# A change to a kernel

A Trainium2 kernel in raw Bass. Each change is traced through the code before it is run; then its result is given, and at the end why.

## The inputs

From the reference program:

~~~python
kernel_name = 'mk_gnn_preln_d4_gnn_r8_9b9afd'
~~~

The reference program's inputs, by name, type and shape:

~~~text
x: float32 [1250, 512]
src: int32 [20000]
dst: int32 [20000]
L0_gnn_W_l: float32 [512, 512]
L0_gnn_b_l: float32 [512]
L0_gnn_W_r: float32 [512, 512]
L0_gnn_gamma: float32 [512]
L0_gnn_beta: float32 [512]
L1_gnn_norm1_g: float32 [512]
L1_gnn_norm1_b: float32 [512]
L1_gnn_norm2_g: float32 [512]
L1_gnn_norm2_b: float32 [512]
L1_gnn_W_conv: float32 [512, 512]
L1_gnn_b_conv: float32 [512]
L1_gnn_Wq: float32 [512, 512]
L1_gnn_Wk: float32 [512, 512]
L1_gnn_Wv: float32 [512, 512]
L1_gnn_Wo: float32 [512, 512]
L1_gnn_proj: float32 [256, 64]
L2_gnn_Ws: float32 [8, 512, 64]
L2_gnn_Wb: float32 [8, 64]
L2_gnn_a_w: float32 [8, 128]
L2_gnn_a_b: float32 [8]
L3_gnn_W: float32 [512, 1536]
~~~

## The kernel

This version passes the check below. Parts that the changes do not touch are left out, as marked.

~~~python
from contextlib import ExitStack
import concourse.bass as bass
from concourse import mybir
ALU = mybir.AluOpType
ACT = mybir.ActivationFunctionType
AX = mybir.AxisListType.X
F32, BF16, F16 = mybir.dt.float32, mybir.dt.bfloat16, mybir.dt.float16
I32, I16 = mybir.dt.int32, mybir.dt.int16
RMAX = bass.bass_isa.ReduceOp.max
N, E, D = 1250, 20000, 512
TILES, ROWS = 10, 125
KD = D // 128
# ... lines 13 to 15 left out
H, DH = 8, 64
# ... lines 17 to 34 left out
QUAD = 4
# ... lines 36 to 51 left out
def gnn_program(nc, a, out, layers=4):
    ctx = ExitStack()
    with ctx:
# ... lines 55 to 62 left out
        cntT = sb("cntT", [128, TILES, N], I16)
# ... lines 64 to 71 left out
        c16 = sb("c16", [128, 2 * H])
# ... lines 73 to 145 left out
        G = 13750
# ... lines 147 to 167 left out
        cntT_16 = [[region(o, [N], F16) for o in base] for base in (
# ... lines 169 to 171 left out
        wv = region(G, [KD, D])
        qf = region(G + 2048, [H, PB * MPERF])
        attn = region(G + 6144, [PB, D])
        attnT = region(G + 7168, [KD, NPERF])
        sq = [region(o, [KD * NPERF]) for o in (G + 11264, G + 12348)]
        kf = region(G + 6144, [H, PB * MPERF])
        qkT = [region(o, [KD * NPERF]) for o in (G + 10240, G + 13372)]
        qfT = [region((G, G + 11264)[h // 4] + PB * NPERF * (h % 4), [PB * NPERF]) for h in range(H)]
        v_perf = region(G + 16800, [PB, H, VA])
        kv_perf = region(5120, [H, PB, VA])
        h_gat = region(G + 6250, [TILES, D])
        ln_hi = region(0, [TILES, N], BF16)
        ln_lo = cntT[:, :, :].bitcast(F16)
        ln_row = [region(o, [N]) for o in (11250, 5000)]
        none_row = [region(12500 + 625 * i, [N], BF16) for i in range(2)]
        v_gat = region(G + 5000, [TILES, H, VA])
        w_gat = region(G + 12700, [KD, H, DH])
        a_rows = region(G + 8750, [H, 2 * DH])
        wb_row = region(G + 16000, [H, DH])
        prod = region(G + 7500, [H, DH])
        ab_row = region(G + 18050, [H])
        tb_rows = region(G + 16800, [N])
        b_bc = [region(G + 1250 * i, [N]) for i in range(2)]
        t_bc = [region(G + 2500 + 1250 * i, [N]) for i in range(2)]
        junk = region(G + 16512, [N], BF16)
        ring = [region(6250 + 1250 * i, [N]) for i in range(RINGS)]
        o_rows = region(12500, [N])
        mask = cnt[:, :, :].bitcast(BF16)
        hT3 = region(5120, [KD, N])
        w_k, w_q, w_v = [region(10120 + 2048 * i, [KD, D]) for i in range(3)]
        k_hi, k_lo, q_hi, q_lo = [region(o, [KD, N], F16) for o in (0, 2500, 21504, 24004)]
        v_pair = region(16384, [TILES, H, 2, DH], F16)
        q_both, k_both, k_rest = [[region(10120 + 1875 * b + 625 * i, [N], F16) for b in range(2)] for i in range(3)]
        o_sum = [region(13870 + 250 * i, [2 * ROWS]) for i in range(2)]
        turned = [region(5120 + 2500 * i, [TILES, 4, ROWS], F16) for i in range(2)]
        row3 = [region(26504 + 1250 * i, [N]) for i in range(ROWS3)]
        log_last = region(AW - N, [N])
        def log_tile(t):
            if t == TILES - 1:
                return log_last
            return (cnt, cntT)[t // HEAD_HALF][:, :, :].rearrange("p t n -> p (t n)").bitcast(F32)[:, N * (t % HEAD_HALF):N * (t % HEAD_HALF) + N]
        psW = [ctx.enter_context(nc.psum_tensor(f"wide{i}", [128, 1536], F32)) for i in range(2)]
        small = ctx.enter_context(nc.psum_tensor("small", [128, 1024], F32))
        psS = [small[:, 0:512], small[:, 512:1024]]
        def shift_ps(h):
            return psW[1][0:3 * TILES, 1024:1024 + ROWS] if h == 0 else small[0:3 * TILES, 384:384 + ROWS]
        turned_a = psW[1][0:ROWS, 0:1024].rearrange("p (b c) -> p b c", b=2)[:, :, 0:4 * ROWS].rearrange("p b (c i) -> p b c i", i=ROWS)
        turned_b = psW[1][0:ROWS, 1024:1024 + 2 * ROWS].rearrange("p (c i) -> p c i", i=ROWS)
        def bank(i):
            if i in (2, 3):
                return psS[i - 2]
            w, b = {0: (1, 0), 1: (1, 1), 4: (0, 2), 5: (0, 0), 6: (0, 1), 7: (1, 2)}[i]
            return psW[w][:, 512 * b:512 * b + 512]
# ... lines 225 to 233 stand in the diff
                "p u (t d) -> p u t d", d=VA)
        names = """ident_set w_gat_in sel_set x_in edges_in vec_in w_in wv_in wo_in edges_f32 edges_turned
# ... lines 236 to 242 stand in the diff
            atT_out o_full  conv_full conv_out wx_full wx_out wa_made c_full
            c_out rows_full rows_out rows_kept cols_turned cols_out gat_w_in ln_made none_made hi_made lo_made2 bb0_in bb1_in
            tb0_in tb1_in max2_made shift_made shift_turned shift_row shift_kept shift_lo_in shift_hi_in masked2
            relu2_made z2_made exp2_made used2 acc2_full acc2_out turned2 ones_set acc_read proj3_full proj3_1 proj3_out v3_full v3_hi v3_out
            stack0_set stack1_set w_maxed w_spread fit_set log_set score3_full score3_read max3_made exp3_made turned3a turned3b
            hi3a hi3b lo3a lo3b pv3_full o3_out folded3 waits_taken var_ready root_out dve_done stored phase_done pool_done""".split()
        S = {n: sem(n) for n in names}
        block = ctx.enter_context(nc.Block())
        class Order:
            def __init__(self, eng, semaphore):
                self.eng, self.sem, self.base, self.n = eng, semaphore, 0, 0
            def __call__(self, ins):
                self.n += 1
                ins.then_inc(self.sem, 1)
                self.eng.wait_ge(self.sem, self.base + self.n)
        def phase_end(eng, n):
            eng.drain().then_inc(S["phase_done"], 1)
            eng.wait_ge(S["phase_done"], 5 * n)
        def after(eng, signal, count):
            if not isinstance(count, int) or count > 0:
                eng.wait_ge(S[signal], count)
        def split_cols(eng, done, dst, rest, src):
            part = [dst[:, i, :] if len(dst.shape) == 3 else dst[:, :, i, :] for i in range(3)]
            done(eng.tensor_copy(part[0], src))
            done(eng.tensor_tensor(rest, src, part[0], ALU.subtract))
            done(eng.tensor_copy(part[1], rest))
            return eng.tensor_tensor(part[2], rest, part[1], ALU.subtract)
        def shift_of(eng, done, h):
            s, w = (lift[0:ROWS, i, :] for i in range(2))
            eng.wait_ge(S["max2_made"], TILES * (h + 1))
            if h == 1:
                eng.wait_ge(S["shift_made"], 1)
            done(eng.tensor_tensor(s, tcol[0:ROWS, h, :], b_max[0:ROWS, h % 2, :], ALU.add))
            done(eng.tensor_scalar(s, s, 0.8, 0.0, ALU.mult, ALU.max))
            done(eng.tensor_scalar(w, b_max[0:ROWS, h % 2, :], -0.2, None, ALU.mult))
            done(eng.tensor_tensor(w, w, s, ALU.subtract))
            if h >= 1:
                eng.wait_ge(S["shift_turned"], h)
            split_cols(eng, done, parts[0:ROWS, :, :], split_rest[0:ROWS, :], w).then_inc(S["shift_made"], 1)
        def has_big_count(eng):
            return eng.value_load(bounds_i[0:1, 3 * TILES:3 * TILES + 1], min_val=0, max_val=1)
        @block.sync
        def _(sp):
            col = "(k p) -> p k"
            sp.dma_start(e_raw[0:GROUPS, 0, :], a["dst"].rearrange("(p e) -> p e", p=GROUPS)).then_inc(S["edges_in"], 16)
            sp.dma_start(e_raw[0:GROUPS, 1, :], a["src"].rearrange("(p e) -> p e", p=GROUPS)).then_inc(S["edges_in"], 16)
            rows = "(k p) n -> p k n"
            sp.dma_start(w_nat[0], a["L0_gnn_W_l"].rearrange(rows, p=128)).then_inc(S["w_in"], 16)
            sp.dma_start(w_nat[1], a["L0_gnn_W_r"].rearrange(rows, p=128)).then_inc(S["w_in"], 16)
            for t in range(0, TILES, 5):
                sp.dma_start(x_nm[0:ROWS, t:t + 5, :], a["x"].rearrange("(t p) f -> p t f", p=ROWS)[:, t:t + 5, :]).then_inc(S["x_in"], 16)
            with nc.allow_non_contiguous_dma(reason="feature vectors as columns, 4 bytes a partition"):
                for i, name in enumerate(["L0_gnn_b_l", "L0_gnn_gamma", "L0_gnn_beta", "L1_gnn_norm1_g",
# ... lines 296 to 313 left out
            sp.dma_start(ab_row, a["L2_gnn_a_b"].partition_broadcast(128)).then_inc(S["gat_w_in"], 16)
            phase_end(sp, 4)
            def sources_in(h):
                sp.dma_start(b_bc[h % 2], rows_kept[H + h, :].partition_broadcast(128)).then_inc(S[f"bb{h % 2}_in"], 16)
            def targets_in(h):
                sp.dma_start(t_bc[h % 2], rows_kept[h, :].partition_broadcast(128)).then_inc(S[f"tb{h % 2}_in"], 16)
            def shift_in(h, signal, lo, hi):
                parts3 = shift_kept[h, :].rearrange("(r i) -> r i", r=3)
                sp.dma_start(ln_hi[ROWS:128, lo:hi, :], parts3.unsqueeze(1).to_broadcast([3, hi - lo, N])).then_inc(S[signal], 16)
            sp.wait_ge(S["rows_out"], 1)
            sp.dma_start(rows_kept, tb_rows[0:2 * H, :]).then_inc(S["rows_kept"], 16)
            sp.wait_ge(S["rows_kept"], 16)
            for h in range(2):
                sources_in(h)
            for h in range(2):
                targets_in(h)
            for h in range(H):
                sp.wait_ge(S["shift_row"], h + 1)
                sp.dma_start(shift_kept[h, :].rearrange("(q c) -> q c", c=ROWS), w_row[:, :]).then_inc(S["shift_kept"], 16)
                sp.wait_ge(S["shift_kept"], 16 * (h + 1))
                if h >= 1:
                    sp.wait_ge(S["masked2"], TILES * (h - 1) + HEAD_HALF)
                shift_in(h, "shift_lo_in", 0, HEAD_HALF)
                if 1 <= h < H - 1:
                    sp.wait_ge(S["relu2_made"], TILES * h)
                    targets_in(h + 1)
                if h + 2 < H:
                    sp.wait_ge(S["max2_made"], TILES * (h + 1))
                    sources_in(h + 2)
                if h >= 1:
                    sp.wait_ge(S["masked2"], TILES * h)
                shift_in(h, "shift_hi_in", HEAD_HALF, TILES)
            phase_end(sp, 5)
            w3 = a["L3_gnn_W"].rearrange(rows, p=128)
            sp.dma_start(w_v, w3[:, :, 2 * D:3 * D]).then_inc(S["w_in"], 16)
            sp.dma_start(w_k, w3[:, :, D:2 * D]).then_inc(S["w_in"], 16)
            sp.dma_start(w_q, w3[:, :, 0:D]).then_inc(S["w_in"], 16)
            def stack(h):
                g, b, own = h // 2, h % 2, slice(DH * (h % 2), DH * (h % 2) + DH)
                for dst, src in ((q_both[b][0:DH, :], q_hi), (q_both[b][DH:128, :], q_lo), (k_both[b][0:DH, :], k_hi),
                                 (k_both[b][DH:128, :], k_hi), (k_rest[b][0:DH, :], k_lo)):
                    sp.dma_start(dst, src[own, g, :]).then_inc(S[f"stack{b}_set"], 16)
            sp.wait_ge(S["proj3_full"], 2 * KD)
            for h in range(H):
                if h < 2:
                    sp.wait_ge(S["proj3_out"], KD + 1)
                elif h % 2 == 0:
                    sp.wait_ge(S["proj3_out"], KD + 1 + h // 2)
                if h >= 2:
                    sp.wait_ge(S["score3_full"], TILES * (h - 1))
                stack(h)
            rows_out = out.rearrange("(t p) f -> p t f", p=ROWS)
            for n, part in ((18, slice(0, D - DH)), (20, slice(D - DH, D))):
                sp.wait_ge(S["acc_read"], H + n)
                sp.dma_start(rows_out[:, :, part], x_nm[0:ROWS, :, part]).then_inc(S["stored"], 16)
            phase_end(sp, 6)
            sp.wait_ge(S["stored"], 32)
# ... lines 371 to 376 stand in the diff
                               pattern=[[-1, 128]], channel_multiplier=1).then_inc(S["ident_set"], 1)
            pool.memset(bar_c[:, :], BARRED).then_inc(S["bars_set"], 1)
            pool.iota(tile_lo, pattern=[[ROWS, TILES]], base=0, **many)
            pool.iota(up_row, pattern=[[1, GROUPS]], base=1, **many)
            done(pool.iota(down_row, pattern=[[-1, GROUPS]], base=GROUPS, **many))
            done(pool.memset(zero_bf[:, :], 0.0))
            pool.iota(iota_h[:, :], pattern=[[1, N]], base=0, **many).then_inc(S["consts_set"], 1)
            pool.memset(keps_c[:, :], KEPS)
            done(pool.memset(half_c[:, :], 0.0))
            for r in range(2):
                pool.memset(half_c[DH * r:DH * r + DH, r:r + 1], 0.5)
            done(pool.memset(sel[:, :, :], 0.0))
            for r in range(3):
                done(pool.affine_select(out=sel[:, :, :], in_=sel[:, :, :], compare_op=ALU.not_equal, fill=1.0, base=-r * TILES,
                                        pattern=[[-1, TILES], [0, 128]], channel_multiplier=1))
            pool.wait_ge(S["ident_set"], 1)
            pool.tensor_copy(ident_bf[:, :], ident[:, :]).then_inc(S["sel_set"], 1)
            pool.memset(hint_c[:, :], HINT)
            done(pool.memset(fold[:, :], 0.0))
            for r in range(2):
                done(pool.affine_select(out=fold[:, :], in_=fold[:, :], compare_op=ALU.not_equal, fill=1.0, base=-r * DH,
                                        pattern=[[-1, DH]], channel_multiplier=1))
            pool.memset(barred_c[:, :], -BARRED)
            done(pool.memset(ident_neg[:, :], 0.0))
            pool.affine_select(out=ident_neg[:, :], in_=ident_neg[:, :], compare_op=ALU.not_equal, fill=-1.0, base=0,
                               pattern=[[-1, 128]], channel_multiplier=1)
            done(pool.affine_select(out=sel_w[:, :], in_=ident_bf[:, :], compare_op=ALU.is_ge, fill=1.0, base=ROWS - 1,
                                    pattern=[[0, 128]], channel_multiplier=-1))
            phase_end(pool, 1)
# ... lines 406 to 411 stand in the diff
                pool.wait_ge(S["uk_max"], H // 2 * (i + 1))
# ... lines 413 to 418 stand in the diff
            for h in range(1, H):
                shift_of(pool, done, h)
            phase_end(pool, 5)
            pool.wait_ge(S["w_maxed"], 1)
            pool.partition_all_reduce(w_all[:, :], w_most[:, :], 128, RMAX).then_inc(S["w_spread"], 1)
            phase_end(pool, 6)
        @block.scalar
        def _(act):
            def copy(dst, src, **k):
                return act.activation(dst, src, ACT.Copy, **k)
            for n in range(2 * KD):
                act.wait_ge(S["w_turned"], n + 1)
                w = (w_a, w_b)[n // KD]
                copy(w[:, n % KD, :], psW[n % 2][:, 512 * (n // 2 % 3):512 * (n // 2 % 3) + 512]).then_inc(S["w_turn_read"], 1)
            def turned_counts(t, r):
                lo, hi = ((0, 4), (4, 8), (8, 10))[r]
                n = 3 * t + r
                act.wait_ge(S["counts_turning"], n + 1)
                src = psS[n % 2][0:ROWS, 0:(hi - lo) * ROWS].rearrange("p (b c) -> p b c", b=hi - lo)
                copy(cntT[0:ROWS, lo:hi, t * ROWS:(t + 1) * ROWS], src).then_inc(S["counts_turn_read"], 1)
            for t in range(TILES):
                if t >= 2:
                    turned_counts(t - 2, 2)
                act.wait_ge(S["tile_counted"], t + 1)
                if t >= 3:
                    act.wait_ge(S["counts_turning"], 3 * (t - 2))
                copy(cnt_f[t % 3][0:ROWS, :], psW[t % 2][0:ROWS, 0:N], accum_out=deg_col[0:ROWS, t:t + 1]).then_inc(S["counts_f32"], 1)
                if t == 0:
                    act.wait_ge(S["bars_set"], 1)
                act.activation(mask[0:ROWS, t, :], psW[t % 2][0:ROWS, 0:N], ACT.Relu, bias=bar_c[0:ROWS, :], scale=-BARRED).then_inc(S["mask_made"], 1)
                for r in range(2 if t >= 1 else 0):
                    turned_counts(t - 1, r)
            for t in (TILES - 2, TILES - 1):
                for r in range(2 if t == TILES - 2 else 0, 3):
                    turned_counts(t, r)
            act.wait_ge(S["deg_turned"], 1)
            copy(row_sb[:, :], psS[1][0:3 * TILES, 0:ROWS]).then_inc(S["deg_row_out"], 1)
            roots = [0]
            def take_root(rows, cols):
                roots[0] += 1
                act.wait_ge(S["var_ready"], roots[0])
                act.activation(root[0:rows, 0:cols], var_eps[0:rows, 0:cols], ACT.Sqrt).then_inc(S["root_out"], 1)
            def scale_y():
                for lo, hi, blocks in ((0, 2, 2), (2, HEAD_HALF, KD), (HEAD_HALF, TILES, KD)):
                    nodes = slice(lo * ROWS, hi * ROWS)
                    for f in range(blocks):
                        act.activation(yT[:, f, nodes], yT[:, f, nodes], ACT.Identity, bias=shf[:, f:f + 1],
                                       scale=scl[:, f:f + 1]).then_inc(S["y_scaled"], 1)
            def upper_part(l, t):
                act.wait_ge(S["h_made"], TILES * l + t + 1)
                act.mul(h_pair[0][0:ROWS, t, :], h32[t % RING][0:ROWS, :], HS).then_inc(S["h1_made"], 1)
            def relu_norm(l, between=None):
                take_root(ROWS, TILES)
                act.wait_ge(S["ln_ready"], l + 1)
                for t in range(TILES):
                    if l < 2 and t >= RING:
                        act.wait_ge(S["h_turned"], TILES * l + t - RING + 1)
                        act.wait_ge(S["h_split"], TILES * l + t - RING + 1)
                        if l == 0:
                            act.wait_ge(S["x_plus_h"], t - RING + 1)
# ... lines 479 to 487 left out
            def widen(l, big):
                for k in range(KD):
                    for j in BY_ACT:
                        n = TILES * (l * KD + k) + j
                        after(act, "cT_used", n - QUAD + 1)
                        copy(cntT_16[l][n % QUAD][0:ROWS, :], cntT[0:ROWS, j, :]).then_inc(S["cT_wide"], 1)
                    with act.If(big > 0):
                        for j in range(TILES):
                            after(act, "lo_used", TILES * (l * KD + k) + j)
                            copy(cntT_16[l][QUAD][0:ROWS, :], cntT[0:ROWS, j, :]).then_inc(S["lo_wide"], 1)
            def log_counts(t):
                own, pair = ln_row[t % 2 if t < TILES - 1 else 0], none_row[t % 2]
                after(act, "lo_made2", t - 1 if t < TILES - 1 else t)
                act.activation(own[0:ROWS, :], cntT[0:ROWS, t, :], ACT.Ln, bias=hint_c[0:ROWS, :]).then_inc(S["ln_made"], 1)
                after(act, "hi_made", t - 1)
                act.activation(pair[0:ROWS, :], cntT[0:ROWS, t, :], ACT.Identity, bias=barred_c[0:ROWS, :],
                               scale=BARRED).then_inc(S["none_made"], 1)
            phase_end(act, 1)
            big = has_big_count(act)
            relu_norm(0)
            widen(0, big)
            act.wait_ge(S["vec_in"], 16 * 10)
            act.wait_ge(S["x_plus_h"], TILES)
# ... lines 511 to 517 left out
            if layers >= 2:
# ... lines 519 to 564 left out
                widen(1, big)
                act.wait_ge(S["agg_full"], 2 * KD)
                act.wait_ge(S["agg_read"], KD)
# ... lines 568 to 658 left out
        def _(dve):
            done = Order(dve, S["dve_done"])
            tt, ts, stt = dve.tensor_tensor, dve.tensor_scalar, dve.scalar_tensor_tensor
            def take_wait():
                dve.sem_inc(S["waits_taken"], 1)
# ... lines 664 to 683 left out
            done(ts(tile_hi, tile_lo, float(ROWS), None, ALU.add))
            done(tt(flag[0], largest, tile_lo.unsqueeze(2).to_broadcast(shape), ALU.is_ge))
            done(tt(flag[1], smallest, tile_hi.unsqueeze(2).to_broadcast(shape), ALU.is_lt))
            done(tt(flag[0], flag[0], flag[1], ALU.mult))
            done(tt(flag[1], flag[0], up, ALU.mult))
            done(dve.tensor_reduce(hi, flag[1], AX, ALU.max))
            done(tt(flag[1], flag[0], down, ALU.mult))
            done(dve.tensor_reduce(rest, flag[1], AX, ALU.max))
            done(ts(lo, rest, -1.0, float(GROUPS), ALU.mult, ALU.add))
            done(ts(hi, hi, 1.0, None, ALU.max))
            done(ts(rest, hi, -1.0, None, ALU.add))
            done(tt(lo, lo, rest, ALU.min))
            done(tt(n_groups, hi, lo, ALU.subtract))
            done(dve.tensor_copy(incl, n_groups))
            for t in range(1, TILES):
                done(tt(incl[:, t:t + 1], incl[:, t - 1:t], n_groups[:, t:t + 1], ALU.add))
            done(tt(excl, incl, n_groups, ALU.subtract))
            for i, r in enumerate((lo, excl, incl)):
                c = dve.tensor_copy(bounds_i[:, i * TILES:(i + 1) * TILES], r)
            c.then_inc(S["bounds_set"], 1)
            dve.wait_ge(S["bounds_set"], 1)
            for g in range(CHUNKS):
                dve.sem_inc(S[f"hot{g}_free"], 2)
            start = dve.value_load(bounds_i[0:1, TILES:TILES + 1], min_val=0, max_val=TILES * GROUPS - 1)
            for t in range(TILES):
                if t == 1:
                    dve.wait_ge(S["x_in"], 32)
                if t >= 1:
                    x_stats(t - 1)
                first = dve.value_load(bounds_i[0:1, t:t + 1], min_val=0, max_val=GROUPS - 1)
                end = dve.value_load(bounds_i[0:1, 2 * TILES + t:2 * TILES + t + 1], min_val=1, max_val=TILES * GROUPS)
                with dve.Fori(start, end) as n:
                    k = nc.s_assert_within(n - start + first, 0, GROUPS - 1,
                                           skip_runtime_bounds_check_because="first + (end - start) <= GROUPS by construction")
                    for g in range(CHUNKS):
                        dve.wait_ge(S[f"hot{g}_free"], n + 1)
                        ts(hot_src[0:ROWS, n % 2, g, :], iota_h[0:ROWS, :], e_col[0:ROWS, 1, k, g:g + 1], None, ALU.is_equal)
                        ts(hot_dst[0:ROWS, n % 2, g, 0:ROWS], iota_h[0:ROWS, t * ROWS:(t + 1) * ROWS],
                           e_col[0:ROWS, 0, k, g:g + 1], None, ALU.is_equal).then_inc(S[f"hot{g}_made"], 1)
                start = end
            roots = [0]
            def rsqrt(dst, var):
                rows, cols = dst.shape
                ts(var_eps[0:rows, 0:cols], var, EPS, None, ALU.add).then_inc(S["var_ready"], 1)
                roots[0] += 1
                dve.wait_ge(S["root_out"], roots[0])
                done(dve.reciprocal(dst, root[0:rows, 0:cols]))
            def ln_stats(l):
                for t in range(0 if l == 3 else TILES - 1, TILES):
                    s = x_stats(t)
                done(s)
                for t in range(TILES):
                    s = dve.bn_aggr(mv[0:ROWS, t, :], bn6[0:ROWS, t, :])
                done(s)
                rsqrt(rstd[0:ROWS, :], mv[0:ROWS, :, 1])
                stt(nbias[0:ROWS, :], mv[0:ROWS, :, 0], -1.0, rstd[0:ROWS, :], ALU.mult, ALU.mult).then_inc(S["ln_ready"], 1)
                for t in range(TILES):
                    dve.wait_ge(S["h_turned"], TILES * l + t + 1)
                    dve.tensor_copy((hT if l < 3 else hT3)[:, :, t * ROWS:(t + 1) * ROWS], psS[t % 2][:, 0:KD * ROWS].rearrange("p (k c) -> p k c", k=KD)).then_inc(S["hT_made"], 1)
                    if l < 2:
# ... lines 744 to 753 stand in the diff
                        tt(cntT_16[l][QUAD][0:ROWS, :], cntT[0:ROWS, j, :], cntT_16[l][QUAD][0:ROWS, :], ALU.subtract).then_inc(S["lo_made"], 1)
                dve.wait_ge(S["agg_full"], l * KD + k + 1)
            def bn_over_nodes(src, ready, gamma, beta, s_out, b_out):
                for f in range(KD):
                    ready(f)
                    for c, (lo, hi) in enumerate(((0, 512), (512, 1024), (1024, N))):
                        s = dve.bn_stats(bns[:, f, c, :], src[:, f, lo:hi])
                done(s)
                for f in range(KD):
                    s = dve.bn_aggr(bnv[:, f, :], bns[:, f, :, :].rearrange("p c s -> p (c s)"))
                done(s)
                rsqrt(s_out[:, :], bnv[:, :, 1])
                done(tt(s_out[:, :], s_out[:, :], gamma, ALU.mult))
                done(tt(b_out[:, :], bnv[:, :, 0], s_out[:, :], ALU.mult))
                return tt(b_out[:, :], beta, b_out[:, :], ALU.subtract)
            def log_parts(t):
                own, pair = ln_row[t % 2 if t < TILES - 1 else 0][0:ROWS, :], none_row[t % 2][0:ROWS, :]
                dve.wait_ge(S["ln_made"], t + 1)
                dve.wait_ge(S["none_made"], t + 1)
                after(dve, "lo_made2", t if t >= 8 else 0)
                tt(ln_hi[0:ROWS, t, :], own, pair, ALU.min).then_inc(S["hi_made"], 1)
                dve.wait_ge(S["hi_made"], t + 1)
                stt(ln_lo[0:ROWS, t, :], ln_hi[0:ROWS, t, :], FLOOR, own, ALU.max, ALU.subtract).then_inc(S["lo_made2"], 1)
            def add_back(base, relu):
                dve.wait_ge(S["y_stats"], base // TILES + 1)
                for f in range(2, KD):
                    ts(yT[:, f, 0:2 * ROWS], yT[:, f, 0:2 * ROWS], scl[:, f:f + 1], shf[:, f:f + 1], ALU.mult, ALU.add).then_inc(S["y_started"], 1)
                if relu:
                    dve.wait_ge(S["x_plus_h"], TILES)
                for t in range(TILES):
                    dve.wait_ge(S["z_turned"], base + t + 1)
                    x, z = x_nm[0:ROWS, t, :], psS[t % 2][0:ROWS, :]
                    (stt(x, z, 0.0, x, ALU.max, ALU.add) if relu else tt(x, x, z, ALU.add)).then_inc(S["x_updated"], 1)
                    if t >= 1:
                        dve.wait_ge(S["x_updated"], base + t)
                        x_stats(t - 1)
                dve.wait_ge(S["x_updated"], base + TILES)
            def sums(h, signal, steps):
                dve.wait_ge(S[signal], steps)
                acc = acc_view(small)
                rd = rden[0:ROWS, :]
                rd2 = rd.rearrange("p (u t) -> p u t", u=2)
                done(ts(rd2, acc[:, :, :, DH], TINY, None, ALU.max))
                done(dve.reciprocal(rd, rd))
                done(tt(head_sum[0:ROWS, :, :, :], acc[:, :, :, 0:DH], rd2.unsqueeze(3).to_broadcast([ROWS, 2, HEAD_HALF, DH]), ALU.mult))
                xs = x_nm[0:ROWS, :, :].rearrange("p t (h d) -> p t h d", h=H)[:, :, h, :]
                tt(xs, xs, head_sum[0:ROWS, :, :, :].rearrange("p u t d -> p (u t) d"), ALU.add).then_inc(S["acc_read"], 1)
            dve.wait_ge(S["counts_f32"], TILES)
            split_cols(dve, done, parts[0:ROWS, :, :], split_rest[0:ROWS, :], deg_col[0:ROWS, :]).then_inc(S["deg_split"], 1)
            dve.wait_ge(S["deg_wide"], 1)
            done(blocks_out(dve.tensor_copy, pos_b, psW[0], 128))
            done(dve.tensor_reduce(bnd[:, 0, 0:1], pos_b[0:1, :], AX, ALU.max))
            done(ts(bnd[:, 0, 0:1], bnd[:, 0, 0:1], EXACT16, None, ALU.is_gt))
            done(dve.tensor_copy(bounds_i[:, 3 * TILES:3 * TILES + 1], bnd[:, 0, 0:1]))
            phase_end(dve, 1)
            big = has_big_count(dve)
# ... lines 810 to 814 left out
            for k in range(KD):
                counts_of_block(0, k, big)
                tt(aggT[:, k, :], psW[k % 2][:, 0:N], rdeg_b, ALU.mult).then_inc(S["agg_taken"], 1)
# ... lines 818 to 821 left out
            if layers >= 2:
# ... lines 823 to 837 left out
                def key_features(h):
                    dve.wait_ge(S["kf_exp"], h + 1)
                    ts(kf[:, h, :], kf[:, h, :], MPERF ** -0.5, KEPS, ALU.mult, ALU.add).then_inc(S["kf_made"], 1)
# ... lines 841 to 844 left out
                def key_values(g):
                    dve.wait_ge(S["kv_full"], g + 1)
                    dve.tensor_copy(kv_perf[:, 2 * g:2 * g + 2, :, :], pair_view(bank((7, 6, 0, 1)[g]))).then_inc(S["kv_out"], 1)
                def attended(g):
                    dve.wait_ge(S["at_full"], g + 1)
                    at = pair_view(bank(2 + g % 2))
                    inv = pz[:, 2 * g:2 * g + 2, :]
                    done(ts(inv, at[:, :, :, DH], KEPS, None, ALU.add))
                    done(dve.reciprocal(inv, inv))
                    for b in range(PB):
                        m = tt(attn[:, b, 2 * DH * g:2 * DH * g + 2 * DH].rearrange("p (h d) -> p h d", h=2), at[:, :, b, 0:DH],
                               inv[:, :, b].unsqueeze(2).to_broadcast([128, 2, DH]), ALU.mult)
                    m.then_inc(S["at_out"], 1)
                half_norms(1)
                dve.wait_ge(S["diag_out"], 1)
                key_most(range(0, 4))
                key_bias(0)
                for h in range(4):
                    key_features(h)
                def value_rows(b):
                    dve.wait_ge(S["v_full"], b + 1)
                    dve.tensor_copy(v_perf[:, b, :, 0:DH], bank((5, 3)[b]).rearrange("p (h d) -> p h d", h=H)).then_inc(S["v_out"], 1)
                value_rows(0)
                half_norms(0)
                dve.wait_ge(S["diag_out"], 2)
                key_most((4, 6, 5, 7))
                query_bias(0)
                key_bias(1)
                for h in range(4, 8):
                    key_features(h)
                    if h < 6:
                        query_bias(h - 3)
                value_rows(1)
                query_bias(3)
                query_bias(4)
                query_bias(5)
                key_values(0)
                key_values(1)
                query_bias(6)
                query_bias(7)
                key_values(2)
                key_values(3)
                for g in range(4):
                    attended(g)
                bn_over_nodes(hT, lambda f: dve.wait_ge(S["hT_made"], TILES * 2), g1_c, b1_c, scl1, shf1)
                phase_end(dve, 3)
                def score_weights(r):
                    own, half = slice(H * r, H * r + H), a_rows[:, :, DH * r:DH * r + DH]
                    for k in range(KD):
                        done(tt(prod, w_gat[:, k, :, :], half, ALU.mult))
                        done(dve.tensor_reduce(wa[:, k, own], prod, AX, ALU.add))
                    done(tt(prod, wb_row, half, ALU.mult))
                    return dve.tensor_reduce(c16[:, own], prod, AX, ALU.add)
                for f in range(KD):
# ... lines 899 to 917 stand in the diff
                    dve.wait_ge(S["conv_out"], f + 1)
                    done(tt(yT[:, f, :], yT[:, f, :], hT[:, f, :], ALU.add))
                bn_over_nodes(yT, add_conv, g2_c, b2_c, scl, shf).then_inc(S["y_stats"], 1)
                add_back(TILES, False)
            else:
                phase_end(dve, 3)
            phase_end(dve, 4)
            if layers >= 3:
                ln_stats(2)
                def values(t):
                    dve.wait_ge(S["wx_full"], t + 1)
                    tt(v_gat[0:ROWS, t, :, 0:DH], psS[t % 2][0:ROWS, :].rearrange("p (h d) -> p h d", h=H), wb_row[0:ROWS, :, :],
                       ALU.add).then_inc(S["wx_out"], 1)
                def largest_source(q):
                    h, i = divmod(q, TILES)
                    if i == 0:
                        dve.wait_ge(S[f"bb{h % 2}_in"], 16 * (h // 2 + 1))
                        after(dve, "shift_made", h - 1)
                    after(dve, "max2_made", q)
                    take_wait()
                    dve.tensor_tensor_reduce(junk[0:ROWS, :], b_bc[h % 2][0:ROWS, :], mask[0:ROWS, i, :], 1.0, 2 * NEG, ALU.subtract, ALU.max,
                                             b_max[0:ROWS, h % 2, i:i + 1]).then_inc(S["max2_made"], 1)
                dve.wait_ge(S["gat_w_in"], 48)
                for t in range(2 * KD - 1, TILES):
                    log_parts(t)
                values(0)
                dve.wait_ge(S["cols_turned"], 1)
                cols = psW[1][0:ROWS, 0:TILES * 2 * H].rearrange("p (t q) -> p q t", t=TILES)
                dve.tensor_copy(tcol[0:ROWS, :, :], cols[:, 0:H, :])
                ts(b08[0:ROWS, :, :], cols[:, H:2 * H, :], 0.8, None, ALU.mult)
                ts(b02[0:ROWS, :, :], cols[:, H:2 * H, :], 0.2, None, ALU.mult).then_inc(S["cols_out"], 1)
                values(1)
                for q in range(LEAD):
                    largest_source(q)
                    if q == TILES - 1:
                        dve.wait_ge(S["cols_out"], 1)
                        shift_of(dve, done, 0)
                    if q % 2 == 1:
                        values(2 + q // 2)
                for n in range(H * TILES):
                    row = ring[n % RINGS][0:ROWS, :]
                    dve.wait_ge(S["masked2"], n + 1)
                    dve.wait_ge(S["relu2_made"], n + 1)
                    tt(row, psW[0][0:ROWS, 0:N], row, ALU.add).then_inc(S["z2_made"], 1)
                    if n + LEAD < H * TILES:
                        largest_source(n + LEAD)
                    if n % TILES == 4 and n >= TILES:
                        sums(n // TILES - 1, "turned2", n // TILES)
                    if n >= H * TILES - TILES:
                        t = n - (H - 1) * TILES
                        if t == 0:
                            dve.wait_ge(S["max2_made"], H * TILES)
                        if t > HEAD_HALF:
                            dve.wait_ge(S["log_set"], t)
                        tt(log_tile(t)[0:ROWS, :], ln_hi[0:ROWS, t, :], ln_lo[0:ROWS, t, :], ALU.subtract).then_inc(S["log_set"], 1)
# ... lines 973 to 975 left out
            if layers >= 4:
# ... lines 977 to 986 left out
                done(tt(unit[:, 3:4], fit[:, 1:2], fit[:, 2:3], ALU.mult))
# ... lines 988 to 1012 left out
                def add_quad(q):
                    dve.wait_ge(S["folded3"], 2 * q + 2)
                    rd = den3[0:ROWS, QUAD * q:QUAD * q + QUAD]
                    done(ts(rd, rd, 0.5, unit[0:ROWS, 3:4], ALU.max, ALU.mult))
                    done(dve.reciprocal(rd, rd))
                    for i in range(QUAD):
                        h, t = divmod(QUAD * q + i, TILES)
                        own = x_nm[0:ROWS, t, DH * h:DH * h + DH]
                        at = 512 + DH * (QUAD * (q % 2) + i)
                        m = stt(own, small[0:ROWS, at:at + DH], den3[0:ROWS, QUAD * q + i:QUAD * q + i + 1], own, ALU.mult, ALU.add)
                    m.then_inc(S["acc_read"], 1)
                dve.wait_ge(S["log_set"], 2 * TILES)
                for n in range(H * TILES + 2):
                    if n < H * TILES:
# ... lines 1027 to 1030 left out
                        dve.tensor_tensor_reduce(row3[n % ROWS3][0:ROWS, :], psW[0][0:ROWS, 0:N], log_tile(t)[0:ROWS, :], 1.0, LOWEST,
                                                 ALU.add, ALU.max, mcol[0:ROWS, t:t + 1]).then_inc(S["score3_read"], 1)
                        dve.wait_ge(S["score3_read"], n + 1)
                        ts(neg_max[0:ROWS, t:t + 1], mcol[0:ROWS, t:t + 1], unit[0:ROWS, 2:3], CAP, ALU.mult, ALU.min).then_inc(S["max3_made"], 1)
                    if n >= 9 and (n - 9) % QUAD == 0 and (n - 9) // QUAD < H * TILES // QUAD - 1:
                        add_quad((n - 9) // QUAD)
                    if 2 <= n < H * TILES + 2:
                        lower(n - 2)
                add_quad(H * TILES // QUAD - 1)
            phase_end(dve, 6)
        @block.tensor
        def _(pe):
# ... lines 1043 to 1058 left out
            for n in range(2 * KD):
# ... lines 1060 to 1065 left out
                m.then_inc(S["w_turned"], 1)
# ... lines 1067 to 1107 left out
            def spread(ps, row, signal):
                for t in range(TILES):
                    m = pe.matmul(block_at(ps, 128, t), sel[:, t, :], row, start=True, stop=True)
                m.then_inc(signal, 1)
# ... lines 1112 to 1126 left out
            def aggregate(l, big):
# ... lines 1128 to 1132 left out
                pe.wait_ge(S["h_split"], TILES * (l + 1))
                for k in range(KD):
                    if k >= 2:
                        pe.wait_ge(S["agg_taken"], l * KD + k - 1)
                    for j in range(TILES):
                        signal, count = widened(l, k, j)
                        pe.wait_ge(S[signal], count)
                        tile(k, j, cntT_16[l][(TILES * (l * KD + k) + j) % QUAD], j == 0).then_inc(S["cT_used"], 1)
                    with pe.If(big > 0):
                        for j in range(TILES):
                            pe.wait_ge(S["lo_made"], TILES * (l * KD + k) + j + 1)
                            tile(k, j, cntT_16[l][QUAD], False).then_inc(S["lo_used"], 1)
                    close(psW[k % 2]).then_inc(S["agg_full"], 1)
# ... lines 1146 to 1156 left out
            big = has_big_count(pe)
            turn_h(0)
            aggregate(0, big)
            for f in range(KD):
                pe.wait_ge(*((S["y_out"], f - 1) if f >= 2 else (S["agg_taken"], KD - 1 + f)))
                for k in range(2 * KD):
                    w, r = ((w_b, hT), (w_a, aggT))[k // KD]
                    if f == 0 and k == KD:
                        pe.wait_ge(S["agg_taken"], KD)
# ... lines 1166 to 1169 left out
            if layers >= 2:
# ... lines 1171 to 1306 left out
                aggregate(1, big)
                pe.wait_ge(S["w_in"], 16 * 5)
                for f in range(KD):
                    if f >= 2:
                        pe.wait_ge(S["conv_out"], f - 1)
                    if f < 2:
                        pe.wait_ge(S["agg_taken"], 2 * KD - 1 + f)
                    for k in range(KD):
                        if f == 0:
                            pe.wait_ge(S["agg_read"], k + 1)
# ... lines 1317 to 1322 left out
            if layers >= 3:
                turn_h(2)
                pe.wait_ge(S["wa_made"], 1)
                pe.matmul(psW[1][0:2 * H, 512:513], c16[0:1, :], ident[0:1, 0:1], start=True, stop=True).then_inc(S["c_full"], 1)
# ... lines 1327 to 1397 left out
            if layers >= 4:
# ... lines 1399 to 1414 left out
                def score(n):
# ... lines 1416 to 1419 left out
                    own = slice(t * ROWS, (t + 1) * ROWS)
                    b = h % 2
                    wide_matmul(pe, psW[0], ROWS, q_both[b][:, own], k_both[b], True, False)
                    wide_matmul(pe, psW[0], ROWS, q_both[b][0:DH, own], k_rest[b][0:DH, :], False, True).then_inc(S["score3_full"], 1)
# ... lines 1424 to 1446 left out
                def fold_pair(pair):
# ... lines 1448 to 1450 left out
                    for s in range(2):
                        at = 512 + DH * (QUAD * (q % 2) + 2 * (pair % 2) + s)
# ... lines 1453 to 1488 left out
~~~

## The check

Each version is built for the chip and then run in the instruction-level simulator with its race detector on. The run must end, and the outputs must be finite and agree with the reference within bounds. A version can fail by a data race, a semaphore race, a deadlock, NaN or inf, wrong values, a read of memory that it has not written, or a refusal by the build. The simulator fills memory that was never written with NaN and refuses most reads of bytes that still belong to an earlier tile.

## Change 1, to the kernel above

~~~diff
--- before.py
+++ after.py
@@ -225,9 +225,9 @@
         def pair_view(ps):
             return ps[:, 0:2 * PB * VA].rearrange("p (h b d) -> p h b d", h=2, b=PB)
         BY_ACT = (0, 1, 2, 3, 4, 6, 7, 8)
-        BY_DVE = (5, 9)
+        BY_POOL = (5, 9)
         def widened(l, k, j):
-            own, signal = (BY_DVE, "cV_wide") if j in BY_DVE else (BY_ACT, "cT_wide")
+            own, signal = (BY_POOL, "cP_wide") if j in BY_POOL else (BY_ACT, "cT_wide")
             return signal, len(own) * (l * KD + k) + own.index(j) + 1
         def acc_view(ps):
             return ps[0:ROWS, 0:1024].rearrange("p (u c) -> p u c", u=2)[:, :, 0:HEAD_HALF * VA].rearrange(
@@ -236,7 +236,7 @@
             edge_cols group_bounds bounds_turned bounds_set consts_set hot0_made hot1_made hot2_made hot3_made
             hot0_free hot1_free hot2_free hot3_free tile_counted counts_f32 mask_made bars_set counts_turning
             counts_turn_read deg_split deg_turned deg_row_out deg_wide ln_ready h_made h_turned hT_made
-            x_plus_h h1_made h_split cT_wide cT_used cV_wide lo_wide lo_made lo_used agg_full agg_taken agg_read w_turned
+            x_plus_h h1_made h_split cT_wide cT_used cP_wide lo_wide lo_made lo_used agg_full agg_taken agg_read w_turned
             w_turn_read y_full y_out y_stats y_scaled y_started z_turned x_updated  qk_full qk_out v_full v_out
             proj_turned proj_out sq_made diag_full diag_out uk_full uk_max kmax_all kbias_set kf_exp
             kf_made uq_full uq_max qf_exp  qf_turned qfT_out kv_full kv_out at_full at_out at_turned
@@ -371,6 +371,12 @@
         @block.gpsimd
         def _(pool):
             done = Order(pool, S["pool_done"])
+            def widen(l):
+                for k in range(KD):
+                    for j in BY_POOL:
+                        n = TILES * (l * KD + k) + j
+                        pool.wait_ge(S["cT_used"], n - QUAD + 1)
+                        pool.tensor_copy(cntT_16[l][n % QUAD][0:ROWS, :], cntT[0:ROWS, j, :]).then_inc(S["cP_wide"], 1)
             many = dict(allow_small_or_imprecise_dtypes=True, channel_multiplier=0)
             done(pool.memset(ident[:, :], 1.0))
             pool.affine_select(out=ident[:, :], in_=ident[:, :], compare_op=ALU.is_equal, fill=0.0, base=0,
@@ -406,6 +412,7 @@
             for t in range(TILES):
                 pool.wait_ge(S["h_made"], t + 1)
                 pool.tensor_tensor(x_nm[0:ROWS, t, :], x_nm[0:ROWS, t, :], h32[t % RING][0:ROWS, :], ALU.add).then_inc(S["x_plus_h"], 1)
+            widen(0)
             phase_end(pool, 2)
             for i in range(2):
                 half = slice(H // 2 * i, H // 2 * i + H // 2)
@@ -413,6 +420,7 @@
                 pool.partition_all_reduce(kmaxa[:, half], kmax[:, half], 128, RMAX).then_inc(S["kmax_all"], 1)
             phase_end(pool, 3)
             phase_end(pool, 4)
+            widen(1)
             pool.wait_ge(S["hT_made"], 3 * TILES)
             pool.memset(v_gat[0:ROWS, :, :, DH], 1.0).then_inc(S["ones_set"], 1)
             pool.wait_ge(S["cols_out"], 1)
@@ -744,10 +752,6 @@
                         dve.wait_ge(S["h1_made"], TILES * l + t + 1)
                         stt(h_pair[1][0:ROWS, t, :], h32[t % RING][0:ROWS, :], HS, h_pair[0][0:ROWS, t, :], ALU.mult, ALU.subtract).then_inc(S["h_split"], 1)
             def counts_of_block(l, k, big):
-                for j in BY_DVE:
-                    n = TILES * (l * KD + k) + j
-                    dve.wait_ge(S["cT_used"], n - QUAD + 1)
-                    dve.tensor_copy(cntT_16[l][n % QUAD][0:ROWS, :], cntT[0:ROWS, j, :]).then_inc(S["cV_wide"], 1)
                 with dve.If(big > 0):
                     for j in range(TILES):
                         dve.wait_ge(S["lo_wide"], TILES * (l * KD + k) + j + 1)
@@ -899,19 +903,17 @@
                     tt(hT[:, f, 0:NPERF], hT[:, f, 0:NPERF], oT[:, f, :], ALU.add)
                     done(ts(hT[:, f, NPERF:N], hT[:, f, NPERF:N], oT[:, f, NPERF - 1:NPERF], None, ALU.add))
                 for k in range(KD):
-                    counts_of_block(1, k, big)
                     if k == 1:
                         dve.wait_ge(S["w_gat_in"], 16 * KD)
                         dve.wait_ge(S["gat_w_in"], 48)
+                        done(score_weights(0))
+                        done(tt(c16[:, 0:H], c16[:, 0:H], ab_row, ALU.add))
+                    if k == 2:
+                        score_weights(1).then_inc(S["wa_made"], 1)
+                    counts_of_block(1, k, big)
                     stt(aggT[:, k, :], psW[k % 2][:, 0:N], scl1[:, k:k + 1], rdeg_b, ALU.mult, ALU.mult).then_inc(S["agg_taken"], 1)
                     dve.wait_ge(S["agg_taken"], KD + k + 1)
                     stt(aggT[:, k, :], pos_b, shf1[:, k:k + 1], aggT[:, k, :], ALU.mult, ALU.add).then_inc(S["agg_read"], 1)
-                    if k in (1, 2):
-                        done(score_weights(k - 1))
-                    if k == 1:
-                        done(tt(c16[:, 0:H], c16[:, 0:H], ab_row, ALU.add))
-                    if k == 2:
-                        dve.sem_inc(S["wa_made"], 1)
                 def add_conv(f):
                     for t in range(max(2 * f - 1, 0), 2 * f + 1):
                         log_parts(t)
~~~

### Trace

Step 1, the hunks in order.
- Hunk 1: `BY_DVE` becomes `BY_POOL = (5, 9)`, and `widened` returns `cP_wide` for those j.
- Hunk 2: the semaphore `cV_wide` is renamed `cP_wide`.
- Hunk 3: a Pool function `widen(l)` reads `cntT[0:ROWS, j, :]`, writes `cntT_16[l][n % QUAD]`, waits on `cT_used` and increments `cP_wide`.
- Hunk 4: `widen(0)` is placed after the Pool `x_plus_h` loop, before `phase_end(pool, 2)`.
- Hunk 5: `widen(1)` is placed after `phase_end(pool, 4)`, before the wait on `hT_made`.
- Hunk 6: the DVE copies are removed from `counts_of_block`, with their `cT_used` waits.
- Hunk 7: `score_weights(0)`, the `ab_row` add and `score_weights(1)` move ahead of `counts_of_block(1, k, big)`; `wa_made` now rides on the last reduce.

Step 2, names and counts. `widened` gives `2 * (l * KD + k) + own.index(j) + 1`. For l=0, k=0: j=5 needs 1, j=9 needs 2. For l=0, k=3, j=9: 8. For l=1, k=0, j=5: 9. For l=1, k=3, j=9: 16. `widen(0)` makes 4 * 2 = 8 increments in the same order and `widen(1)` makes 8 more, so totals match. No `cV_wide` remains on the printed lines, and `cP_wide` is in the names list.

Step 3, is the Pool copy legal? Source int16 in SBUF, destination F16 in SBUF, 125 partitions from 0 on both sides. The Trainium skill bars GpSimd from PSUM only; neither operand is in PSUM, and `tensor_copy` is among its operations. Each core works on its own partitions of `cntT`, which ACT wrote before the phase 1 barrier, so no core reads another core's fresh output.

Step 4, slots in `widen(0)`. First trip n=5, slot 1: the last tenant is n=1, written by ACT, and the wait is `cT_used` >= 2, raised by the tile that read n=1. Second trip n=9, slot 1: waits 6, raised by the read of n=5. Middle trip k=2, j=5: n=25, slot 1, waits 22, the read of n=21. Last trip n=39, slot 3, waits 36, the read of n=35. ACT refills by the same rule, for example n=13 waits 10, after the read of n=9. PE consumes only after `pe.wait_ge(S[signal], count)`. `cT_used` comes from one engine whose matmuls complete in program order. The wide slots are therefore ordered both ways in layer 0.

Step 5, can layer 0 block? Pool reaches `widen(0)` after ten `x_plus_h` increments, each waiting only on `h_made`, which ACT's `relu_norm(0)` makes in turn. ACT in `relu_norm(0)` waits on `x_plus_h` up to t - RING + 1, which Pool supplies before widening. PE waits `h_split` >= 10, then needs n=0..4 from ACT. ACT's j=4 waits `cT_used` >= 1, and j=6 waits 3; Pool's n=5 waits 2. PE can use n=0 and n=1 before needing n=5, so the chain advances. `phase_end(pool, 2)` comes after all eight, and the PE tiles those copies wait on need no phase 2 barrier on the printed lines. Layer 0 runs through.

Step 6, where is `aggregate(1, big)` relative to the phases? On DVE, the order is `phase_end(dve, 3)`, then definitions and the hT update, then `for k in range(KD):` with `counts_of_block(1, k, big)`, then `add_back(TILES, False)`, then `phase_end(dve, 4)`. The DVE work of layer 1 thus lies between barriers 3 and 4. `counts_of_block` ends in `dve.wait_ge(S["agg_full"], l * KD + k + 1)`, which for l=1, k=0 asks for 5.

Step 7, who raises `agg_full` to 5? Only `close(psW[k % 2]).then_inc(S["agg_full"], 1)` in `aggregate` is printed. Layer 0 makes four. The fifth follows the loop over j for l=1, k=0, in which PE at j=5 waits `cP_wide` >= 9 (step 2). Layer 0 left `cP_wide` at 8. The ninth is the first increment of `widen(1)`.

Step 8, when does Pool reach `widen(1)`? The hunk reads `phase_end(pool, 3)`, `phase_end(pool, 4)`, `widen(1)`. `phase_end` increments `phase_done` by one after a drain and then executes `eng.wait_ge(S["phase_done"], 5 * n)`; for n=4 that is 20. Each engine gives one increment per phase. DVE has given three when it stands at `agg_full` >= 5. The other four can each give at most a fourth, since each then waits for 20. The greatest value is 4 * 4 + 3 = 19. Pool waits for 20 and never issues n=45.

Step 9, could another route open the ring? DVE needs `agg_full` 5, PE needs `cP_wide` 9, Pool needs `phase_done` 20, and that needs DVE past its wait. The `If` on `big` does not matter: the j loop of PE stands outside it, and the DVE wait on `agg_full` also stands outside it. In the earlier version DVE itself made these copies inside the phase, so the ring is new. ACT's `widen(1, big)` supplies only j=0..4 and then n=46 waits `cT_used` >= 43; PE stops after n=44 with 45 used, so ACT can go on to fill n=46, 47 and 48, but j=5 still never arrives.

Step 10, the moved score weights. At k=1 the waits on `w_gat_in` and `gat_w_in` still precede `score_weights(0)`, and `done` closes each step before the next reads `prod` or `c16`. At k=2 the final reduce carries `wa_made`, with all earlier writes already closed by `done`, so PE's read of `c16` would be covered. These lines come after k=0, where DVE is already stopped. Some region definitions and SP loads are left out, so any overlap there cannot be judged.

Step 11, weighing. Nothing in layer 0 or in the changed operands shows a race or an illegal instruction. The ring of steps 6 to 9 is met on every schedule, in the first block of the second aggregation, whatever the data. The forecast is a hang: PE on `cP_wide` >= 9, DVE on `agg_full` >= 5 and Pool on `phase_done` >= 20.

Verdict before the run: it deadlocks (chance of passing: 2 in 100).

### Result

The version deadlocked.

~~~text
DeadlockException: Deadlock detected!
simulate(): machine quiescent with 50 timeline(s) still parked — deadlock:
  core 0 I-1017: parked on SemWait { wait: SyncWait { sync_type: semaphore, id: 142, ant_name: Some("cT_used"), wait_mode: sem_ge_imm, wait_value: Some(47), wait_reg: None }, receive_overhead_ns: 8 }
  core 0 I-10444: parked on SemWait { wait: SyncWait { sync_type: semaphore, id: 143, ant_name: Some("cP_wide"), wait_mode: sem_ge_imm, wait_value: Some(9), wait_reg: None }, receive_overhead_ns: 29 }
[cut]
~~~

## Trying a fix

Steps 6 to 9 found this: I-10444, asking for `cP_wide` 9, is PE at j=5 of layer 1, and I-1017, asking for `cT_used` 47, is ACT at n=50. The message is cut there. `widen(1)` must run before Pool's fourth barrier.

~~~diff
--- before.py
+++ after.py
@@ -420,6 +420,6 @@
                 pool.partition_all_reduce(kmaxa[:, half], kmax[:, half], 128, RMAX).then_inc(S["kmax_all"], 1)
             phase_end(pool, 3)
+            widen(1)
             phase_end(pool, 4)
-            widen(1)
             pool.wait_ge(S["hT_made"], 3 * TILES)
             pool.memset(v_gat[0:ROWS, :, :, DH], 1.0).then_inc(S["ones_set"], 1)
~~~

Pool now fills n=45 between barriers 3 and 4, once `cT_used` reaches 42, so PE gets its ninth `cP_wide` and `agg_full` can reach 5. Slots 1 and 3 have ACT tenants first, and `log_parts` overwrites `cntT` only after `agg_full` 8, which follows all sixteen copies. The risk left is the moved score weights, whose SP loads and some overlapping regions are not printed. A pass is likely. Chance of passing: 88 in 100.

The patched version passed the check.

The pass confirms that `widen(1)` between barriers 3 and 4 cures the deadlock, and that no second fault stood behind it in the simulator; the patched version was not run on a chip. All eight Pool copies of layer 1 stay on Pool, so no part of the change is given up. The moved score weights passed with the rest, and no run tested them alone.

## Why change 1 failed

The rule that decides is read from the code: in a barrier that waits for all five engines, an engine may not wait before it has supplied every count that another engine needs to arrive there. Before the change DVE made these copies itself inside the phase, so the fourth barrier did not stand before the copies of layer 1. A chip would hang too (not run): the Trainium skill's page on hangs lists unsatisfiable semaphore waits as a cause.

The trace in hindsight. Steps 6 to 8 decided it, and they hold: the barrier comes before the producer's call, while the consumer's work lies ahead of the same barrier.

Step 10 left open whether the moved score weights overlap a region that is not printed. The patched version keeps those lines and the same Pool copies, and the simulator found no fault there.

To carry over. When work moves to another engine in a kernel with all-engine phase barriers, check that the new engine supplies, before it waits at a barrier, every count that another engine needs to reach that barrier.
